# A change to a kernel

A Trainium2 kernel in raw Bass. Each change is traced through the code before it is run; then its result is given, and at the end why.

## The inputs

The reference program's inputs, by name, type and shape:

~~~text
x: float32 [3125, 256]
src: int32 [50000]
dst: int32 [50000]
edge_weight1: float32 [50000, 1]
L0_gnn_mW1: float32 [513, 256]
L0_gnn_mb1: float32 [256]
L0_gnn_ln_g: float32 [256]
L0_gnn_ln_b: float32 [256]
L0_gnn_mW2: float32 [256, 256]
L0_gnn_mb2: float32 [256]
L0_gnn_uW1: float32 [512, 256]
L0_gnn_ub1: float32 [256]
L0_gnn_uW2: float32 [256, 256]
L0_gnn_ub2: float32 [256]
L0_mix_Wqkv: float32 [1536, 256]
L0_mix_Wout: float32 [256, 512]
L0_mix_bout: float32 [256]
L0_ffn_gamma: float32 [256]
L0_ffn_beta: float32 [256]
L0_ffn_Wr: float32 [256, 8]
L0_ffn_br: float32 [8]
L0_ffn_W1: float32 [8, 256, 512]
L0_ffn_b1: float32 [8, 512]
L0_ffn_W2: float32 [8, 512, 256]
L0_ffn_b2: float32 [8, 256]
~~~

## The kernel

This version passes the check below. Parts that the changes do not touch are left out, as marked.

~~~python
import concourse.bass as bass
from concourse import mybir
from contextlib import ExitStack
# ... lines 4 to 9 stand in the diff
ALU = mybir.AluOpType
ACT = mybir.ActivationFunctionType
AX = mybir.AxisListType
# ... lines 13 to 15 left out
class Steps:
    def __init__(self, engine, semaphore):
        self.engine, self.semaphore, self.count, self.turns = engine, semaphore, 0, None
    def did(self, instruction):
        instruction.then_inc(self.semaphore, 1)
        self.count += 1
    def join(self):
        self.engine.wait_ge(self.semaphore, self.count if self.turns is None else self.turns + self.count)
# ... lines 24 to 28 left out
def gps_layer(nc, x, src, dst, edge_weight1, mW1, mb1, ln_g, ln_b, mW2, mb2, uW1, ub1, uW2, ub2,
              Wqkv, Wout, bout, gamma, beta, Wr, br, W1, b1, W2, b2, out):
    N, D = x.shape
    E = src.shape[0]
    NP = 125
    NB = N // NP
    EC = E // NP
    KD = D // 128
    G = 2
    UE = 128 * G
# ... lines 39 to 44 stand in the diff
    PLACES = RUNS * CHUNK
    UNIT_CHUNKS = UE // CHUNK
    UNITS = ((E + NB * GROUPS * (CHUNK - 1)) // CHUNK + NB * (UNIT_CHUNKS - 1)) // UNIT_CHUNKS
    TILES = UNITS * G
    CHUNKS = UNITS * UNIT_CHUNKS
    LOADS = 4
    LT = TILES // LOADS
# ... lines 52 to 55 left out
    NE, _, HID = W1.shape
    HC = HID // 128
    TOPK = 2
# ... lines 59 to 68 stand in the diff
    with ctx:
        def sem(name):
            return ctx.enter_context(nc.semaphore(name))
        base = (nc.sbuf_base + 31) // 32 * 32
        place, size_of, filled, cursor = {}, {}, {}, [base]
        def region(name, size):
            place[name], size_of[name], filled[name] = cursor[0], size, 0
            cursor[0] += (size + 31) // 32 * 32
# ... lines 77 to 83 stand in the diff
        def inside(name, shape, dt, owner):
            t = at(name, shape, dt, owner, filled[owner])
            filled[owner] += nbytes(shape, dt)
            assert filled[owner] <= size_of[owner], (owner, name, filled[owner])
            return t
        NODE = NB * D * 4
# ... lines 90 to 100 left out
        res = at("res_t", [128, NB, D], F32, "res")
        xn = at("xn_t", [128, NB, D], F32, "blocks")
        agg = at("agg_t", [128, NB, D], F32, "blocks")
        xnT = at("xnT_t", [128, NB, KD, 128], F32, "turned")
# ... lines 105 to 110 stand in the diff
            t = at(name, shape, dt, owner, early[0])
            early[0] += nbytes(shape, dt)
            return t
        src_i, dst_i = (first_use(n, [128, EC], I32) for n in ("src_i_t", "dst_i_t"))
        d2_f, src_f, row_f, place_f = (first_use(n, [128, EC], F32) for n in ("d2_f_t", "src_f_t", "row_f_t", "place_f_t"))
# ... lines 116 to 151 stand in the diff
        wout_nat = at("wout_nat_t", [128, KD, NQ], F32, "work", 28672)
        dst_stage = [at(f"dst_stage{i}", [128, D], F32, "work", 1024 * i) for i in range(2)]
        kv_sq = at("kv_sq_t", [128, 2 * NQ], F32, "work", 2048)
# ... lines 155 to 184 left out
        BATCH = 5
# ... lines 186 to 206 left out
        iota = s("iota", [128, 256])
        earlier = s("earlier", [128, 128])
# ... lines 209 to 230 left out
        wmean = at("wmean", [128, KD * 2 * HEADS], F32, "work", 15360)
        lb_bc = at("lb_bc_t", [128, KD, 128], F32, "work", 17408)
        shift = at("shift_t", [128, D], F32, "work", 18432)
# ... lines 234 to 239 stand in the diff
        fence = s("fence", [1, TURN])
        nw_t = s("nw_t", [128, 2, G])
# ... lines 242 to 282 left out
        def bank(b, n=512, rows=128, first=0):
            return ps[0:rows, b, first:first + n]
        edges_in, x_in, mw1_in, bw_in = sem("edges_in"), sem("x_in"), sem("mw1_in"), sem("bw_in")
        wmix_in, small_in, upd_w_in, uw1_in = sem("wmix_in"), sem("small_in"), sem("upd_w_in"), sem("uw1_in")
        zeros_out, recs_in = sem("zeros_out"), sem("recs_in")
        consts, fills, sort_consts = sem("consts"), sem("fills"), sem("sort_consts")
        dve_step, act_step, pool_step = sem("dve_step"), sem("act_step"), sem("pool_step")
# ... lines 290 to 301 stand in the diff
        kv_ps, sq_sb, v_sb, ss_ok, kvsd_ok, kn_ok, dots_ps = (sem(n) for n in (
            "kv_ps", "sq_sb", "v_sb", "ss_ok", "kvsd_ok", "kn_ok", "dots_ps"))
        wrg_ok, router_ps, logit0_ok, hpre_ps, mixed_ps, mixed_ok, hpre_sb = (sem(n) for n in (
            "wrg_ok", "router_ps", "logit0_ok", "hpre_ps", "mixed_ps", "mixed_ok", "hpre_sb"))
        wkv_centered, diag_ok, mixP_ps, mixP_sb, mixG_ps, mixG_sb = (sem(n) for n in (
            "wkv_centered", "diag_ok", "mixP_ps", "mixP_sb", "mixG_ps", "mixG_sb"))
        row_in = [sem(f"row_in{k}") for k in range(TURN)]
        hot_ready, hotT_ps, hotT_sb, pre_ps, pre_sb, msg1_sb, msg1n_sb = (sem(n) for n in (
            "hot_ready", "hotT_ps", "hotT_sb", "pre_ps", "pre_sb", "msg1_sb", "msg1n_sb"))
        hot_weight, rstd_ok, newton_step = sem("hot_weight"), sem("rstd_ok"), sem("newton_step")
        msg1T_ps, msg1T_sb, msg1T_lo_sb, w2_split, msg2_ps, msg2_sb, sum_ps, sum_sb = (sem(n) for n in (
            "msg1T_ps", "msg1T_sb", "msg1T_lo_sb", "w2_split", "msg2_ps", "msg2_sb", "sum_ps", "sum_sb"))
        aggT_ps, aggT_sb, hid_ps, hid_pre, hid_sb, upd_ps, x2_ok = (sem(n) for n in (
            "aggT_ps", "aggT_sb", "hid_ps", "hid_pre", "hid_sb", "upd_ps", "x2_ok"))
        var2_ok, sd2_ok, rstd2_ok, xm_ok, x2T_ps, x2T_sb, logit_ps = (sem(n) for n in (
            "var2_ok", "sd2_ok", "rstd2_ok", "xm_ok", "x2T_ps", "x2T_sb", "logit_ps"))
        gap_ok, exp_ok, hotk_ok, route_ps, tile_ok = (sem(n) for n in (
            "gap_ok", "exp_ok", "hotk_ok", "route_ps", "tile_ok"))
        token_ok, xm_out, total_in, list_ok, list_read, list_ps, rows_ok = (sem(n) for n in (
            "token_ok", "xm_out", "total_in", "list_ok", "list_read", "list_ps", "rows_ok"))
        w1_in, w2_in = sem("w1_in"), sem("w2_in")
        slot_in = [sem(f"slot_in{k}") for k in range(4)]
        added = [sem(f"added{i}") for i in range(2)]
        total_zero, gate_ok, sz_sb = sem("total_zero"), sem("gate_ok"), sem("sz_sb")
        sum_in, sum_ok = [sem(f"sum_in{g}") for g in range(5)], sem("sum_ok")
        sxT_ps, sxT_sb, sh_ps, sh_pre, sh_sb, shT_ps, shT_lead, shT_sb, sy_ps, sy_sb = (sem(n) for n in (
# ... lines 328 to 334 stand in the diff
        LAST = UNITS + 9
        PEEL = (UNITS // TURN - 1) * TURN
# ... lines 337 to 346 left out
        def after(engine, semaphore, count):
            if not isinstance(count, int) or count > 0:
                engine.wait_ge(semaphore, count)
# ... lines 350 to 379 left out
        def _(sp):
            sp.dma_start(src_i[0:NP, :], src.rearrange("(p c) -> p c", p=NP)).then_inc(src_in, 16)
            sp.dma_start(dst_i[0:NP, :], dst.rearrange("(p c) -> p c", p=NP)).then_inc(edges_in, 16)
            sp.dma_start(d2_f[0:NP, :], edge_weight1.rearrange("(p c) a -> p (c a)", p=NP)).then_inc(edges_in, 16)
# ... lines 384 to 390 stand in the diff
            sp.dma_start(bw[0:1, :], mb1.rearrange("(a n) -> a n", a=1)).then_inc(bw_in, 16)
            sp.dma_start(bw[1:2, :], mW1[2 * D:2 * D + 1, :]).then_inc(bw_in, 16)
            sp.dma_start(w2c_raw[:], mW2.rearrange("(k p) n -> p k n", p=128)).then_inc(small_in, 16)
            with nc.allow_non_contiguous_dma("vectors of 256 values, one value a partition"):
                for t, v in ((g_col, ln_g), (b_col, ln_b), (ub1_col, ub1), (gamma_col, gamma), (beta_col, beta)):
                    sp.dma_start(t[:], v.rearrange("(k p) -> p k", p=128)).then_inc(small_in, 16)
                sp.dma_start(mb2_bc[:], mb2.partition_broadcast(128)).then_inc(small_in, 16)
                sp.dma_start(wr_sb[:], Wr.rearrange("(k p) e -> p k e", p=128)).then_inc(small_in, 16)
                sp.dma_start(br_bc[:], br.partition_broadcast(128)).then_inc(small_in, 16)
            sp.dma_start(bias_bc[:], ub2.partition_broadcast(128)).then_inc(upd_w_in, 16)
            sp.dma_start(bout_bc[:], bout.partition_broadcast(128)).then_inc(upd_w_in, 16)
# ... lines 402 to 409 stand in the diff
                  .then_inc(recs_in, 16)
            sp.dma_start(flat(totals[1]).rearrange("p (a b) -> p a b", b=125),
                         zero_chunks[:, 0:125].unsqueeze(1).broadcast_to([128, N * D // 128 // 125, 125]))\
              .then_inc(total_zero, 16)
            for t in range(NB):
                sp.wait_ge(dst_sb, t + 1)
# ... lines 416 to 418 left out
            sp.wait_ge(mixG_sb, KD)
            sp.dma_start(uw1_sb[:], uW1.rearrange("(k p) n -> p k n", p=128)).then_inc(uw1_in, 16)
            sp.wait_ge(pre_ps, UNITS)
            for e in range(NE):
                sp.dma_start(w1_sb[:, e], W1[e].rearrange("(k p) h -> p k h", p=128)).then_inc(w1_in, 16)
            sp.dma_start(b1_bc[:].rearrange("p e h -> p (e h)"),
                         b1.rearrange("e h -> (e h)").partition_broadcast(128)).then_inc(w1_in, 16)
            sp.wait_ge(x2_ok, NB)
            for e in range(NE):
                sp.dma_start(w2_sb[:, e], W2[e].rearrange("(k p) n -> p k n", p=128)).then_inc(w2_in, 16)
            sp.dma_start(b2_bc[:].rearrange("p e n -> p (e n)"),
                         b2.rearrange("e n -> (e n)").partition_broadcast(128)).then_inc(w2_in, 16)
            sp.dma_start(totals[0][0:N].rearrange("(p t) d -> p t d", p=NP), res[0:NP]).then_inc(total_in, 16)
            for i in range(2):
                sp.wait_ge(added[i], 8 * SLOT_TILES)
            for g in range(5):
                F = slice(PART * g, PART * (g + 1))
                sp.dma_start(sum_a[:, F], flat(totals[0])[:, F]).then_inc(sum_in[g], 16)
            for g in range(5):
                F = slice(PART * g, PART * (g + 1))
                sp.wait_ge(sum_ok, g + 1)
                sp.dma_start(flat(out)[:, F], sum_a[:, F]).then_inc(stored, 16)
            sp.wait_ge(stored, 80)
        @block.gpsimd
        def _(pool):
            st = Steps(pool, pool_step)
            st.did(pool.iota(iota[:], [[1, 256]], channel_multiplier=0, allow_small_or_imprecise_dtypes=True))
            st.did(pool.memset(ident[:], 0.0))
# ... lines 447 to 452 stand in the diff
            pool.affine_select(out=earlier[:], in_=ones[:], compare_op=ALU.is_gt, fill=0.0, base=0,
                               pattern=[[1, 128]], channel_multiplier=-1).then_inc(consts, 1)
            st.did(pool.affine_select(out=bw_sel[:], in_=ones[0:2, :], compare_op=ALU.is_ge, fill=0.0, base=0,
                                      pattern=[[1, 128]], channel_multiplier=-NP))
            st.join()
            pool.affine_select(out=bw_sel[:], in_=bw_sel[:], compare_op=ALU.is_ge, fill=0.0, base=NP - 1,
                               pattern=[[-1, 128]], channel_multiplier=NP).then_inc(consts, 1)
            pool.memset(eps2_col[:], EPS * EPS).then_inc(consts, 1)
# ... lines 461 to 479 stand in the diff
                               pattern=[[0, GROUPS]], channel_multiplier=1).then_inc(sort_consts, 1)
            pool.iota(run_of[:], [[1, RUN_ROWS]], channel_multiplier=0,
# ... lines 482 to 490 stand in the diff
            for g in range(GROUPS):
                pool.wait_ge(sort_ok, g + 1)
                pool.wait_ge(chunk_ok, g + 1)
                for j in range(RUNS):
# ... lines 495 to 501 stand in the diff
            HALF = TURN // 2
            LATER = 3
# ... lines 504 to 538 left out
            pool.iota(token[:], [[0, TOPK], [1, NB]], base=1, channel_multiplier=NB,
                      allow_small_or_imprecise_dtypes=True).then_inc(token_ok, 1)
            pool.iota(spare_row[:], [[0, 1]], base=N + 1, channel_multiplier=1,
                      allow_small_or_imprecise_dtypes=True).then_inc(token_ok, 1)
# ... lines 543 to 564 left out
                fetch(n + AHEAD)
        @block.tensor
# ... lines 567 to 573 stand in the diff
                    m = turn(bank(4 - 2 * c + q // 4, 128, first=q % 4 * 128), wkv_nat[:, q, c * 128:c * 128 + 128], 128)
                m.then_inc(wT_ps, 1)
            for j in range(QC):
# ... lines 577 to 602 stand in the diff
                              group_d[0:NB + 1, :], start=True, stop=True).then_inc(prep_ps, 1)
                    pe.wait_ge(prep_ok, UNITS_LE_OK)
                    pe.matmul(bank(6, UNITS, rows=1), ones[0:NB, 0:1], unit_le[0:NB, :], start=True, stop=True)\
                      .then_inc(prep_ps, 1)
# ... lines 607 to 625 stand in the diff
            pe.wait_ge(wrg_ok, 1)
            for k in range(KD):
# ... lines 628 to 698 left out
                                  start=(j == 0), stop=(j == QC - 1))
                m.then_inc(mixG_ps, 1)
# ... lines 701 to 710 stand in the diff
            for c, blocks in enumerate(CH):
                t0, nb = blocks[0], len(blocks)
# ... lines 713 to 897 left out
        def stage_dst(act, t):
            act.wait_ge(tab_ps, t + 1)
            if t >= 2:
                act.wait_ge(dst_out[t % 2], 16 * (t // 2))
            act.activation(dst_stage[t % 2][0:NP, :], bank(4 + t % 2, D, rows=NP), ACT.Copy).then_inc(dst_sb, 1)
# ... lines 903 to 908 stand in the diff
            A(wkvT[:, 1, :], ps[:, 2:4, :].rearrange("p a n -> p (a n)"), ACT.Copy).then_inc(wT_sb, 1)
            act.wait_ge(wT_ps, 3)
            A(woutT[:].rearrange("p j n -> p (j n)"), ps[:, 0:2, :].rearrange("p a n -> p (a n)"), ACT.Copy)\
                .then_inc(wT_sb, 1)
            act.wait_ge(sort_consts, N_SORT)
            act.wait_ge(prep_ok, BOUNDS_OK)
# ... lines 915 to 931 stand in the diff
            for t in range(NB):
                act.wait_ge(xnT_ps, t + 1)
                A(xnT[:, t, :, 0:NP], bank(t % 2, KD * NP).rearrange("p (k n) -> p k n", k=KD), ACT.Copy)\
# ... lines 935 to 938 left out
            for t in range(NB):
# ... lines 940 to 943 left out
                A(kv_sq[0:NP, :], ps[0:NP, b:b + 2, :].rearrange("p a n -> p (a n)"), ACT.Square).then_inc(sq_sb, 1)
                if t >= 2:
                    act.wait_ge(dots_ps, t - 1)
                A(v_n[t % 2][0:NP, :], ps[0:NP, b + 1, :], ACT.Copy).then_inc(v_sb, 1)
                act.wait_ge(ss_ok, t + 1)
                A(kv_ss[0:NP, :], kv_ss[0:NP, :], ACT.Sqrt, bias=eps_col[0:NP, :], scale=1.0 / HD).then_inc(kvsd_ok, 1)
# ... lines 950 to 952 left out
            for c in range(KD):
                act.wait_ge(mixG_ps, c + 1)
                A(mixG[:, c, :], bank(2 + c, D), ACT.Copy, scale=1.0 / N).then_inc(mixG_sb, 1)
# ... lines 956 to 963 stand in the diff
                for f in range(KD):
                    m = A(xnT[:, blocks[0]:blocks[0] + len(blocks), f, 0:NP],
# ... lines 966 to 968 left out
            def edge_step(n, k):
                m_ = n - 6
                if here(m_, UNITS):
# ... lines 972 to 974 left out
                    A(msg1T_f[:, k % 2], bank(3 + k % 2, 128, first=SPLIT), ACT.Copy).then_inc(msg1T_sb, 1)
                m_ = n - 5
                kk = (k - 5) % TURN
                if here(m_, UNITS):
                    act.wait_ge(rstd_ok, m_ // 2 + 1 if isinstance(m_, int) else pairs + (k - 5) // 2 + 1)
                    after(act, msg1T_ps, m_ - 1)
                    for j in range(G):
                        m = A(msg1n[:, (k + 1) % 2, j, :], msg1[:, kk, j, :], ACT.Identity,
                              bias=nw_b[:, kk, j:j + 1], scale=nw_y[:, kk, j:j + 1])
# ... lines 984 to 999 left out
            pairs = 0
            for n in range(-1, TURN):
                edge_step(n, n % TURN)
            with act.Fori(1, UNITS // TURN - 1) as i:
                pairs = TURN // 2 * i
# ... lines 1005 to 1041 left out
            def slots_step(n, k):
                m_ = n - 3
                if here(m_, SLOT_TILES):
# ... lines 1045 to 1048 left out
                    A(slot_z[(k + 1) % 2][:], slot_y[(k + 1) % 2][:], ACT.Copy,
                      scale=gate_now[:, (k + 3) % 4:(k + 3) % 4 + 1]).then_inc(sz_sb, 1)
                m_ = n + 1
                if here(m_, SLOT_TILES):
                    act.wait_ge(sxT_ps, m_ + 1)
                    after(act, sh_ps, m_ - 1)
                    for c in range(KD):
                        m = A(slot_xT[(k + 1) % 2][:, c, :], bank(0, 128, first=c * 128), ACT.Identity,
                              bias=beta_col[:, c:c + 1], scale=gamma_col[:, c:c + 1])
# ... lines 1058 to 1081 left out
        def _(dve):
            st = Steps(dve, dve_step)
            def step(ins):
                st.did(ins)
# ... lines 1086 to 1091 stand in the diff
            step(dve.tensor_scalar(row_f[R], row_f[R], ROUND, None, ALU.add))
            step(dve.tensor_scalar(row_f[R], row_f[R], -ROUND, None, ALU.add))
# ... lines 1094 to 1104 stand in the diff
            step(dve.tensor_tensor_scan(cum_f[B], count_f[B], count_f[B], 0.0, ALU.add, ALU.bypass))
            by_group = lambda t: t[B].rearrange("p (g c) -> p g c", c=GC)
            step(dve.tensor_tensor(count_f[B], cum_f[B], count_f[B], ALU.subtract))
# ... lines 1108 to 1111 left out
            dve.tensor_copy(nw_t[B, 0, 0:1], group_k[B, 0:1]).then_inc(prep_ok, 1)
# ... lines 1113 to 1116 left out
            dve.tensor_copy(nw_t[B, 0, 0:1], unit_n[B]).then_inc(prep_ok, 1)
            step(dve.tensor_tensor_scan(first_k[B], group_k[B], group_k[B], 0.0, ALU.add, ALU.bypass))
            step(dve.tensor_tensor(first_k[B], first_k[B], group_k[B], ALU.subtract))
            step(dve.tensor_tensor(group_c[B], group_c[B], first_k[B], ALU.add))
# ... lines 1121 to 1128 stand in the diff
            dve.wait_ge(prep_ps, FIRST_PS)
            units = bank(6, 1, rows=NB + 1, first=EC)
            dve.scalar_tensor_tensor(group_d[C], units.broadcast_to([NB + 1, GROUPS]), float(UNIT_CHUNKS), group_c[C],
# ... lines 1132 to 1171 stand in the diff
            land(GROUPS - 1)
            dve.wait_ge(small_in, 16 * SMALL)
# ... lines 1174 to 1182 left out
            dve.memset(nw_t[:], 0.0).then_inc(wrg_ok, 1)
# ... lines 1184 to 1226 left out
            for t in range(NB):
# ... lines 1228 to 1239 left out
                dve.tensor_tensor(k_n[t % 2][R].rearrange("p (h d) -> p h d", d=HD),
                                  ps[R, b, :].rearrange("p (h d) -> p h d", d=HD),
                                  kv_rs[R].unsqueeze(2).broadcast_to([NP, HEADS, HD]), ALU.mult).then_inc(kn_ok, 1)
# ... lines 1243 to 1246 left out
            st.did(dve.tensor_copy(pair(k_n[0][0:HD, :])[:, :, 0:HD], pair(bank(6, rows=HD))[:, :, 0:HD]))
            st.did(dve.tensor_copy(pair(k_n[0][HD:128, :])[:, :, HD:128], pair(ps[HD:128, 6, :])[:, :, HD:128]))
# ... lines 1249 to 1254 stand in the diff
            blk = {}
            nw = Steps(dve, newton_step)
# ... lines 1257 to 1283 left out
            def edge_step(n, k, turn_rows):
# ... lines 1285 to 1290 left out
                if here(m_, UNITS):
                    after(dve, sum_ps, m_ - TURN + 1)
                    rows = recs[:, bass.ds(G * m_, G), 1:2]
# ... lines 1294 to 1443 left out
            for g in range(KT // BATCH):
                if g >= 2:
                    dve.wait_ge(list_read, g - 1)
                C = slice(BATCH * g, BATCH * g + BATCH)
                wide = lambda v, n: v[R, C].unsqueeze(2).broadcast_to([NP, BATCH, n])
# ... lines 1449 to 1527 left out
~~~

## The check

Each version is built for the chip and then run in the instruction-level simulator with its race detector on. The run must end, and the outputs must be finite and agree with the reference within bounds. A version can fail by a data race, a semaphore race, a deadlock, NaN or inf, wrong values, a read of memory that it has not written, or a refusal by the build. The simulator fills memory that was never written with NaN and refuses most reads of bytes that still belong to an earlier tile. The race detector takes semaphore waits and drains, with what follows from them, as order. Queue order serves between TensorE's matmuls and transposes, except in the row-tile case below; on another engine it does not order a compute instruction's write after an earlier compute instruction's read, whatever the distance. It also counts as data races, when nothing orders them, two engines on one PSUM bank and 32-partition quadrant, reads included; two matmuls from different row tiles of one tiling mode into one bank and quadrant; and two Pool instructions in which different Q7 cores both read or both write the same 16 partitions, the cores being counted from each operand's start partition. A wait on an engine's compute instruction covers its earlier compute instructions. Most reads of SBUF or PSUM bytes last written under another tensor's name are refused, padding included.

## Change 1, to the kernel above

~~~diff
--- before.py
+++ after.py
@@ -4,6 +4,7 @@
 F32 = mybir.dt.float32
 F32R = mybir.dt.float32r
 F16 = mybir.dt.float16
+BF16 = mybir.dt.bfloat16
 I32 = mybir.dt.int32
 U32 = mybir.dt.uint32
 U16 = mybir.dt.uint16
@@ -39,6 +40,9 @@
     TURN = 10
     CHUNK = 4
     GC = 25
+    GP = (GC + 1) // 2
+    FIELDS = 3
+    PIECES = 6
     GROUPS = EC // GC
     RUNS = -(-(NP * GC + NB * (CHUNK - 1)) // (CHUNK * 128))
     RUN_ROWS = 128 * RUNS
@@ -59,10 +63,10 @@
     SLOT_TILES = (TOPK * N + NE * 127) // 128
     KT = TOPK * NB
     HR = NP + 2
-    assert EC % GC == 0 and TILES % LOADS == 0 and LT <= 128 and CHUNK * RUN_ROWS <= 4096
+    assert EC % GC == 0 and TILES % LOADS == 0 and LT <= 128 and CHUNK * RUN_ROWS <= 4096 and NP + 2 <= 128
     assert NP * NB == N and NP * EC == E and SLOT_TILES % 2 == 0 and D == 256
     dst_table = nc.dram_tensor("dst_table", [N, D], F32).ap()
-    sorted_edges = nc.dram_tensor("sorted_edges", [2 * CHUNKS + GROUPS * RUN_ROWS, 4 * CHUNK], F32).ap()
+    sorted_edges = nc.dram_tensor("sorted_edges", [2 * CHUNKS + GROUPS * RUN_ROWS, FIELDS * CHUNK], F32).ap()
     xm_table = nc.dram_tensor("xm_table", [N, D], F32).ap()
     totals = [nc.dram_tensor(f"total{i}", [N + 128, D], F32).ap() for i in range(2)]
     ctx = ExitStack()
@@ -77,7 +81,7 @@
         def at(name, shape, dt, owner, byte=0):
             return nc.alloc_sbuf_tensor_at(name, shape, dt, offset=place[owner] + byte)
         def nbytes(shape, dt):
-            n = {F16: 2, U16: 2}.get(dt, 4)
+            n = {F16: 2, BF16: 2, U16: 2}.get(dt, 4)
             for k in shape[1:]:
                 n *= k
             return (n + 31) // 32 * 32
@@ -105,6 +109,7 @@
         src_hi = at("src_hi_t", [128, NB, D], F32R, "src_hi")
         src_lo = at("src_lo_t", [128, NB, D], F32R, "src_lo")
         recs = at("recs_t", [128, TILES, 4], F32, "edges")
+        recs_r = at("recs_r_t", [128, TILES, 4], F32R, "edges")
         onehot = at("onehot_t", [128, NB, EC], F16, "turned")
         early = [0]
         def first_use(name, shape, dt, owner="blocks"):
@@ -116,36 +121,47 @@
         place_i, place_j = (first_use(n, [128, EC], I32) for n in ("place_i_t", "place_j_t"))
         blk_h = first_use("blk_h_t", [128, EC], F16)
         run_of = first_use("run_of_t", [32, RUN_ROWS], F32)
-        reached = first_use("reached_t", [32, 2, RUN_ROWS], F32)
-        zero_chunks = first_use("zero_chunks_t", [128, CHUNKS * 4 * CHUNK // 128 // 8], F32)
+        reached_f = first_use("reached_f_t", [32, RUN_ROWS], F32)
+        reached = first_use("reached_t", [32, 2, RUN_ROWS], BF16)
+        zero_chunks = first_use("zero_chunks_t", [128, CHUNKS * FIELDS * CHUNK // 128 // 8], F32)
         assert early[0] <= NODE
         early[0] = 20000
         count_f, cum_f = (first_use(n, [32, EC], F32, "turned") for n in ("count_f_t", "cum_f_t"))
-        from_f = first_use("from_f_t", [32, EC], F32R, "turned")
+        from_f = first_use("from_f_t", [32, EC], F32, "turned")
+        from_i, from_j = (at(n, [32, EC], I32, "work", 8256 + 1600 * i) for i, n in enumerate(("from_i_t", "from_j_t")))
+        from_h = at("from_h_t", [32, 2, EC], F16, "work", 11456)
         group_n, group_k, group_o, group_d, group_c, first_k = (
             first_use(n, [32, GROUPS], F32, "turned")
             for n in ("group_n_t", "group_k_t", "group_o_t", "group_d_t", "group_c_t", "first_k_t"))
-        group_i = first_use("group_i_t", [32, GROUPS], I32, "turned")
+        group_i, group_j = (first_use(n, [32, GROUPS], I32, "turned") for n in ("group_i_t", "group_j_t"))
+        group_h = first_use("group_h_t", [32, GROUPS, 2], BF16, "turned")
         unit_n = first_use("unit_n_t", [32, 1], F32, "turned")
         unit_i = first_use("unit_i_t", [32, 1], I32, "turned")
         unit_e = first_use("unit_e_t", [32, 1], F32, "turned")
         half_col = first_use("half_col_t", [32, 1], F32, "turned")
         assert early[0] <= NODE
-        earlier_h = at("earlier_h_t", [128, 128], F16, "src_lo")
-        pick_h = at("pick_h_t", [128, 2 * NB - 1], F16, "src_lo", 256)
-        spread_f = at("spread_f_t", [32, NB * NP], F32, "src_hi")
-        spread = at("spread_t", [32, NB * NP], F32R, "src_lo", 384)
-        unit_le = at("unit_le_t", [32, UNITS], F32, "src_lo", 12928)
-        backward = at("backward_t", [32, 32], F32, "src_lo", 13952)
-        assert 2 * NODE >= 2 * GC * 4 * (128 + 4 * PLACES) + GC * 4 * PLACES
-        lane_hot_e = at("lane_hot_e_t", [128, 2, GC, 128], F32R, "src_hi")
-        place_val = at("place_val_t", [128, 2, GC, 4, PLACES], F32R, "src_hi", 2 * GC * 512)
-        place_hot = at("place_hot_t", [128, GC, PLACES], F32, "src_hi", 2 * GC * 512 + 2 * GC * 16 * PLACES)
-        lane_e, place_e, dst_e, row_e = (at(n, [128, EC], F32, "work", 1600 * i)
-                                         for i, n in enumerate(("lane_e_t", "place_e_t", "dst_e_t", "row_e_t")))
-        w_hi_e, w_lo_e = (at(n, [128, EC], F32R, "work", 1600 * (4 + i)) for i, n in enumerate(("w_hi_e_t", "w_lo_e_t")))
-        sort_sb = at("sort_sb_t", [128, GROUPS, RUNS, CHUNK, 4], F32, "edges")
-        table_in = at("table_in_t", [128, LOADS, 512], F32, "work", 20480)
+        earlier_h = at("earlier_h_t", [128, 128], F16, "src_lo", 16384)
+        pick_h = at("pick_h_t", [128, 2 * NB - 1], F16, "src_lo", 16640)
+        unit_le = at("unit_le_t", [32, UNITS], F32, "src_lo", 14336)
+        backward = at("backward_t", [32, 32], F32, "src_lo", 15360)
+        sorting = [0]
+        def sort_use(name, shape, dt):
+            t = at(name, shape, dt, "src_hi", sorting[0])
+            sorting[0] += nbytes(shape, dt)
+            assert sorting[0] <= NODE + 14336
+            return t
+        lane_hot_e = sort_use("lane_hot_e_t", [128, 2, GP, 128, 2], BF16)
+        place_val = sort_use("place_val_t", [128, 2, GP, PIECES, PLACES, 2], BF16)
+        place_hot = sort_use("place_hot_t", [128, GP, PLACES, 2], BF16)
+        part_w = sort_use("part_w_t", [128, PLACES], F32)
+        pieces = sort_use("pieces_t", [128, 2, PIECES, PLACES], F32)
+        pairs_f = at("pairs_f_t", [128, 128, 2], F32, "work", 14336)
+        pair_iota = at("pair_iota_t", [128, 128, 2], BF16, "work", 15360)
+        rest_f = at("rest_f_t", [128, EC], F32, "work", 6656)
+        edge_h = at("edge_h_t", [128, PIECES + 2, GROUPS, 2 * GP], BF16, "work")
+        lane_h, place_h, dst_hi_h, dst_lo_h, row_h, w1_h, w2_h, w3_h = (edge_h[:, i] for i in range(PIECES + 2))
+        sort_sb = at("sort_sb_t", [128, GROUPS, RUNS, CHUNK, FIELDS], F32, "edges")
+        table_in = at("table_in_t", [128, LOADS, FIELDS * 128], F32, "work", 20480)
         bias_bc = at("bias_bc_t", [128, D], F32, "work", 32768)
         bout_bc = at("bout_bc_t", [128, D], F32, "work", 33792)
         wkv_nat = at("wkv_nat_t", [128, 2 * QC, D], F32, "work", 20480)
@@ -234,6 +250,7 @@
         beta_bc = at("beta_bc_t", [128, KD, 128], F32, "work", 14336)
         chunk_to = s("chunk_to", [128, GROUPS, RUNS], I32)
         run_row = s("run_row", [128, RUNS])
+        run_to = s("run_to", [128, RUNS])
         token = s("token", [128, TOPK * NB])
         spare_row = s("spare_row", [128, 1])
         stage_idx = s("stage_idx", [128, 2, TURN], I32)
@@ -290,12 +307,13 @@
         wT_ps, wT_sb = sem("wT_ps"), sem("wT_sb")
         src_in, onehot_ok, place_ps, placed, prep_ps, prep_ok = (sem(n) for n in (
             "src_in", "onehot_ok", "place_ps", "placed", "prep_ps", "prep_ok"))
+        from_in = sem("from_in")
         COUNTS_PS, STARTS_PS, FIRST_PS, RUNS_D_PS, UNITS_PS = range(1, 6)
         CHUNKS_OK, UNITS_N_OK, FROM_OK, RUNS_D_OK, UNITS_LE_OK, BOUNDS_OK, UNITS_OK = range(1, 8)
         reached_ok, sort_in, sort_ps, sort_ok, chunk_ps, chunk_ok = (sem(n) for n in (
             "reached_ok", "sort_in", "sort_ps", "sort_ok", "chunk_ps", "chunk_ok"))
         scattered, table_ps = sem("scattered"), sem("table_ps")
-        table_sb = sem("table_sb")
+        table_sb, w_lo_ok = sem("table_sb"), sem("w_lo_ok")
         var_ok, sd_ok, xn_ok, xnT_ps, xnT_sb = sem("var_ok"), sem("sd_ok"), sem("xn_ok"), sem("xnT_ps"), sem("xnT_sb")
         pads_ok, tab_ps, tab_sb, dst_sb = sem("pads_ok"), sem("tab_ps"), sem("tab_sb"), sem("dst_sb")
         dst_out = [sem(f"dst_out{i}") for i in range(2)]
@@ -328,7 +346,8 @@
             "sxT_ps", "sxT_sb", "sh_ps", "sh_pre", "sh_sb", "shT_ps", "shT_lead", "shT_sb", "sy_ps", "sy_sb"))
         w2_lead_ok, w2_rest_ok = sem("w2_lead_ok"), sem("w2_rest_ok")
         stored = sem("stored")
-        N_CONST, N_FILL, N_SORT = 4, 1, 6
+        N_CONST, N_FILL, N_SORT = 4, 1, 5
+        SORT_IN = 2 + PIECES
         N_DST = [(NB + 1) // 2, NB // 2]
         SMALL = 9
         CH = [list(range(t, min(t + 4, NB))) for t in range(0, NB, 4)]
@@ -384,7 +403,6 @@
             sp.dma_start(wkv_nat[:], Wqkv[NQ:3 * NQ, :].rearrange("(q p) c -> p q c", p=128)).then_inc(wmix_in, 16)
             sp.dma_start(wout_nat[:], Wout.rearrange("(o p) f -> p o f", p=128)).then_inc(wmix_in, 16)
             sp.dma_start(wq_nat[:], Wqkv[0:NQ, :].rearrange("(q p) c -> p q c", p=128)).then_inc(wmix_in, 16)
-            sp.dma_start(res[0:NP], x.rearrange("(p t) d -> p t d", p=NP)).then_inc(x_in, 16)
             for k in range(KD):
                 sp.dma_start(mw1_sb[:, k], mW1[0:2 * D, :].rearrange("(a k p) n -> k p a n", a=2, p=128)[k])\
                   .then_inc(mw1_in, 16)
@@ -402,8 +420,10 @@
             sp.dma_start(uw2_sb[:], uW2.rearrange("(k p) n -> p k n", p=128)).then_inc(upd_w_in, 16)
             sp.wait_ge(fills, N_FILL)
             sp.dma_start(sorted_edges[0:CHUNKS].rearrange("(p a b) f -> p a (b f)", p=128, a=8),
-                         zero_chunks[:].unsqueeze(1).broadcast_to([128, 8, CHUNKS * 4 * CHUNK // 128 // 8]))\
+                         zero_chunks[:].unsqueeze(1).broadcast_to([128, 8, CHUNKS * FIELDS * CHUNK // 128 // 8]))\
               .then_inc(zeros_out, 16)
+            sp.wait_ge(from_in, 32)
+            sp.dma_start(res[0:NP], x.rearrange("(p t) d -> p t d", p=NP)).then_inc(x_in, 16)
             def load_table():
                 sp.wait_ge(scattered, 16 * GROUPS * RUNS)
                 sp.dma_start(table_in[0:LT], sorted_edges[0:CHUNKS].rearrange("(g p q) f -> p g (q f)", g=LOADS, p=LT))\
@@ -447,6 +467,7 @@
             st.did(pool.memset(ones[:], 1.0))
             st.did(pool.memset(eps_col[:], EPS))
             pool.memset(zero_chunks[:], 0.0).then_inc(fills, 1)
+            st.did(pool.memset(edge_h[:, :, :, GC:2 * GP], 0.0))
             st.join()
             pool.affine_select(out=ident[:], in_=ident[:], compare_op=ALU.not_equal, fill=1.0, base=0,
                                pattern=[[-1, 128]], channel_multiplier=1).then_inc(consts, 1)
@@ -461,19 +482,18 @@
             one_h = pool.memset(earlier_h[:], 1.0)
             st.did(one_h)
             st.did(pool.memset(pick_h[:], 0.0))
-            st.did(pool.memset(spread_f[:], 1.0))
+            st.did(pool.iota(pairs_f[:], [[1, 128], [0, 2]], channel_multiplier=0,
+                             allow_small_or_imprecise_dtypes=True))
             st.did(pool.memset(half_col[:], 0.5))
             st.did(pool.iota(group_c[:], [[RUN_ROWS, GROUPS]], base=CHUNKS, channel_multiplier=0,
                              allow_small_or_imprecise_dtypes=True))
             st.did(pool.memset(group_k[:], 0.0))
             st.did(pool.memset(unit_n[:], 0.0))
             st.join()
-            pool.affine_select(out=earlier_h[:], in_=earlier_h[:], compare_op=ALU.is_gt, fill=0.0, base=0,
-                               pattern=[[1, 128]], channel_multiplier=-1).then_inc(sort_consts, 1)
+            st.did(pool.affine_select(out=earlier_h[:], in_=earlier_h[:], compare_op=ALU.is_gt, fill=0.0, base=0,
+                                      pattern=[[1, 128]], channel_multiplier=-1))
             pool.affine_select(out=pick_h[:], in_=pick_h[:], compare_op=ALU.not_equal, fill=1.0, base=1 - NB,
                                pattern=[[1, 2 * NB - 1]], channel_multiplier=0).then_inc(sort_consts, 1)
-            st.did(pool.affine_select(out=spread_f[:], in_=spread_f[:], compare_op=ALU.is_ge, fill=0.0, base=0,
-                                      pattern=[[1, NB * NP]], channel_multiplier=-NP))
             st.did(pool.affine_select(out=backward[:], in_=ident[0:32, 0:32], compare_op=ALU.not_equal, fill=-1.0, base=-1,
                                       pattern=[[1, 32]], channel_multiplier=-1))
             pool.affine_select(out=group_c[:], in_=group_c[:], compare_op=ALU.is_ge, fill=0.0, base=-NB,
@@ -482,9 +502,13 @@
                       allow_small_or_imprecise_dtypes=True).then_inc(sort_consts, 1)
             pool.iota(run_row[:], [[128, RUNS]], channel_multiplier=1,
                       allow_small_or_imprecise_dtypes=True).then_inc(sort_consts, 1)
-            st.join()
-            pool.affine_select(out=spread[:], in_=spread_f[:], compare_op=ALU.is_ge, fill=0.0, base=NP - 1,
-                               pattern=[[-1, NB * NP]], channel_multiplier=NP).then_inc(sort_consts, 1)
+            st.did(pool.tensor_copy(pair_iota[:], pairs_f[:]))
+            st.join()
+            st.did(pool.affine_select(out=earlier_h[:], in_=earlier_h[:], compare_op=ALU.is_ge, fill=64.0, base=NP - 1,
+                                      pattern=[[0, 128]], channel_multiplier=-1))
+            st.join()
+            pool.affine_select(out=earlier_h[:], in_=earlier_h[:], compare_op=ALU.is_ge, fill=1.0, base=NP,
+                               pattern=[[0, 128]], channel_multiplier=-1).then_inc(sort_consts, 1)
             def carry_wait(k):
                 st.did(pool.tensor_tensor(fence[:, k:k + 1], eps_col[0:1, :], eps_col[0:1, :], ALU.add))
             pool.wait_ge(zeros_out, 16)
@@ -495,7 +519,7 @@
                     pool.indirect_dma_start(
                         out=sorted_edges, out_offset=bass.IndirectOffsetOnAxis(chunk_to[:, g, j:j + 1], 0),
                         in_=sort_sb[:, g, j].rearrange("p c f -> p (c f)"), in_offset=None).then_inc(scattered, 16)
-            pool.wait_ge(table_sb, LOADS)
+            pool.wait_ge(w_lo_ok, LOADS)
             pool.wait_ge(mixG_sb, KD)
             for i in range(2):
                 pool.wait_ge(dst_out[i], 16 * N_DST[i])
@@ -567,7 +591,19 @@
         def _(pe):
             def turn(out_, in_, rows):
                 return pe.transpose(out_, in_, ident[0:rows, 0:rows])
+            pe.wait_ge(sort_consts, N_SORT)
+            for b in range(NB):
+                pe.wait_ge(onehot_ok, b + 1)
+                m = pe.matmul(bank(6, EC, rows=NB), pick_h[0:NP, NB - 1 - b:2 * NB - 1 - b], onehot[0:NP, b, :],
+                              start=(b == 0), stop=(b == NB - 1))
+            m.then_inc(prep_ps, 1)
             pe.wait_ge(consts, N_CONST)
+            pe.wait_ge(prep_ok, CHUNKS_OK)
+            pe.matmul(bank(7, GROUPS, rows=NB + 1, first=320), earlier[0:NB, 0:NB + 1], group_k[0:NB, :],
+                      start=True, stop=True).then_inc(prep_ps, 1)
+            pe.wait_ge(prep_ok, UNITS_N_OK)
+            pe.matmul(bank(6, 1, rows=NB + 1, first=EC), earlier[0:NB, 0:NB + 1], unit_n[0:NB, :],
+                      start=True, stop=True).then_inc(prep_ps, 1)
             pe.wait_ge(wmix_in, 48)
             for c in range(KD):
                 for q in range(2 * QC):
@@ -577,26 +613,13 @@
                 for o in range(KD):
                     m = turn(bank(j // 2, 128, first=j % 2 * D + o * 128), wout_nat[:, o, j * 128:j * 128 + 128], 128)
             m.then_inc(wT_ps, 1)
-            pe.wait_ge(sort_consts, N_SORT)
-            for b in range(NB):
-                pe.wait_ge(onehot_ok, b + 1)
-                m = pe.matmul(bank(6, EC, rows=NB), pick_h[0:NP, NB - 1 - b:2 * NB - 1 - b], onehot[0:NP, b, :],
-                              start=(b == 0), stop=(b == NB - 1))
-            m.then_inc(prep_ps, 1)
-            pe.wait_ge(prep_ok, CHUNKS_OK)
-            pe.matmul(bank(7, GROUPS, rows=NB + 1, first=320), earlier[0:NB, 0:NB + 1], group_k[0:NB, :],
-                      start=True, stop=True).then_inc(prep_ps, 1)
-            pe.wait_ge(prep_ok, UNITS_N_OK)
-            pe.matmul(bank(6, 1, rows=NB + 1, first=EC), earlier[0:NB, 0:NB + 1], unit_n[0:NB, :],
-                      start=True, stop=True).then_inc(prep_ps, 1)
-            pe.wait_ge(prep_ok, FROM_OK)
+            pe.wait_ge(from_in, 32)
             pe.wait_ge(wT_sb, KD + 1)
             for b in range(NB):
                 if b >= 4:
                     pe.wait_ge(placed, b - 3)
-                pe.matmul(bank(b % 4, EC, rows=NP), earlier_h[0:NP, 0:NP], onehot[0:NP, b, :], start=True, stop=False)
-                pe.matmul(bank(b % 4, EC, rows=NP), spread[0:NB, b * NP:b * NP + NP], from_f[0:NB, :],
-                          start=False, stop=True).then_inc(place_ps, 1)
+                pe.matmul(bank(b % 4, EC, rows=NP), earlier_h[0:HR, 0:NP], onehot[0:HR, b, :], start=True, stop=True)\
+                  .then_inc(place_ps, 1)
                 if b == 3:
                     pe.wait_ge(prep_ok, RUNS_D_OK)
                     pe.matmul(bank(7, GROUPS, rows=NB + 1, first=352), backward[0:NB + 1, 0:NB + 1],
@@ -607,19 +630,19 @@
             pe.wait_ge(placed, NB)
             pe.wait_ge(prep_ok, BOUNDS_OK)
             for g in range(GROUPS):
-                pe.wait_ge(sort_in, 5 * (g + 1))
+                pe.wait_ge(sort_in, SORT_IN * (g + 1))
                 if g >= 2:
                     pe.wait_ge(sort_ok, g - 1)
                     pe.wait_ge(chunk_ok, g - 1)
                 for c in range(GC):
-                    m = pe.matmul(bank(g % 2, 4 * PLACES), lane_hot_e[0:NP, g % 2, c, :],
-                                  place_val[0:NP, g % 2, c].rearrange("p v t -> p (v t)"),
+                    m = pe.matmul(bank(g % 2, PIECES * PLACES), lane_hot_e[0:NP, g % 2, c // 2, :, c % 2],
+                                  place_val[0:NP, g % 2, c // 2].rearrange("p v t b -> p (v t) b")[:, :, c % 2],
                                   start=(c == 0), stop=(c == GC - 1))
                 m.then_inc(sort_ps, 1)
                 pe.wait_ge(reached_ok, g + 1)
                 for j in range(RUNS):
-                    m = pe.matmul(bank(4 + g % 2, 1, first=j), reached[0:NB + 1, g % 2, j * 128:j * 128 + 128],
-                                  group_n[0:NB + 1, g:g + 1], start=True, stop=True)
+                    m = pe.matmul(bank(4 + g % 2, 2, first=2 * j), reached[0:NB + 1, g % 2, j * 128:j * 128 + 128],
+                                  group_h[0:NB + 1, g, :], start=True, stop=True)
                 m.then_inc(chunk_ps, 1)
             pe.wait_ge(sort_ok, GROUPS)
             pe.wait_ge(chunk_ok, GROUPS)
@@ -701,10 +724,10 @@
             pe.wait_ge(recs_in, 16)
             for g in range(LOADS):
                 if g >= 2:
-                    pe.wait_ge(table_sb, g - 1)
-                for v in range(4):
-                    m = turn(bank(6 + g % 2, LT, first=v * LT), table_in[0:LT, g].rearrange("p (e f) -> p f e", f=4)[:, v, :],
-                             LT)
+                    pe.wait_ge(w_lo_ok, g - 1)
+                for v in range(FIELDS):
+                    m = turn(bank(6 + g % 2, LT, first=v * LT),
+                             table_in[0:LT, g].rearrange("p (e f) -> p f e", f=FIELDS)[:, v, :], LT)
                 m.then_inc(table_ps, 1)
             pe.wait_ge(mixG_sb, KD)
             pe.wait_ge(uw1_in, 16)
@@ -903,6 +926,9 @@
         @block.scalar
         def _(act):
             A = act.activation
+            act.wait_ge(prep_ok, FROM_OK)
+            for i in range(2):
+                act.dma_start(onehot[NP + i:NP + i + 1], from_h[0:NB, i, :]).then_inc(from_in, 16)
             act.wait_ge(wT_ps, 1)
             A(wkvT[:, 0, :], ps[:, 4:6, :].rearrange("p a n -> p (a n)"), ACT.Copy).then_inc(wT_sb, 1)
             act.wait_ge(wT_ps, 2)
@@ -915,17 +941,20 @@
             def reach(g):
                 if g >= 2:
                     act.wait_ge(chunk_ps, g - 1)
-                A(reached[0:NB + 1, g % 2], run_of[0:NB + 1], ACT.Sign, bias=group_o[0:NB + 1, g:g + 1]).then_inc(act_step, 1)
+                after(act, reached_ok, g)
+                A(reached_f[0:NB + 1], run_of[0:NB + 1], ACT.Sign, bias=group_o[0:NB + 1, g:g + 1]).then_inc(act_step, 1)
                 act.wait_ge(act_step, g + 1)
-                A(reached[0:NB + 1, g % 2], reached[0:NB + 1, g % 2], ACT.Identity, bias=half_col[0:NB + 1, :], scale=0.5)\
+                A(reached[0:NB + 1, g % 2], reached_f[0:NB + 1], ACT.Identity, bias=half_col[0:NB + 1, :], scale=0.5)\
                     .then_inc(reached_ok, 1)
             reach(0)
             for g in range(GROUPS):
                 if g + 1 < GROUPS:
                     reach(g + 1)
                 act.wait_ge(sort_ps, g + 1)
-                A(sort_sb[:, g].rearrange("p j c f -> p f j c"),
-                  bank(g % 2, 4 * PLACES).rearrange("p (f j c) -> p f j c", f=4, c=CHUNK), ACT.Copy).then_inc(sort_ok, 1)
+                after(act, chunk_ok, g - 1)
+                A(pieces[:, g % 2].rearrange("p v t -> p (v t)"), bank(g % 2, PIECES * PLACES), ACT.Copy)
+                A(sort_sb[:, g, :, :, 1], bank(g % 2, PLACES, first=2 * PLACES).rearrange("p (j c) -> p j c", c=CHUNK),
+                  ACT.Copy).then_inc(sort_ok, 1)
             act.wait_ge(consts, N_CONST)
             act.wait_ge(var_ok, 1)
             A(rstd[0:NP], meanvar[0:NP, :, 1], ACT.Sqrt, bias=eps_col[0:NP, :]).then_inc(sd_ok, 1)
@@ -956,8 +985,10 @@
             act.wait_ge(scattered, 16 * GROUPS * RUNS)
             for g in range(LOADS):
                 act.wait_ge(table_ps, g + 1)
-                A(recs[:, g * LT:g * LT + LT, :].rearrange("p t f -> p f t"),
-                  bank(6 + g % 2, 4 * LT).rearrange("p (f t) -> p f t", f=4), ACT.Copy).then_inc(table_sb, 1)
+                A(recs[:, g * LT:g * LT + LT, 0:2].rearrange("p t f -> p f t"),
+                  bank(6 + g % 2, 2 * LT).rearrange("p (f t) -> p f t", f=2), ACT.Copy)
+                w_hi = recs_r[:, g * LT:g * LT + LT, 2]
+                A(w_hi, bank(6 + g % 2, LT, first=2 * LT), ACT.Copy).then_inc(table_sb, 1)
             act.wait_ge(small_in, 16 * SMALL)
             for c, blocks in enumerate(CH):
                 act.wait_ge(hpre_ps, c + 1)
@@ -1086,6 +1117,8 @@
                 st.join()
             R = slice(0, NP)
             B, C = slice(0, NB), slice(0, NB + 1)
+            by_col = lambda t: t[R].rearrange("p (g c) -> p g c", c=GC)
+            edge = lambda t: t[R, :, 0:GC]
             dve.wait_ge(src_in, 16)
             step(dve.tensor_copy(src_f[R], src_i[R]))
             step(dve.tensor_scalar(row_f[R], src_f[R], 1.0 / NB, 0.5 / NB - 0.5, ALU.mult, ALU.add))
@@ -1094,11 +1127,6 @@
             step(dve.scalar_tensor_tensor(blk_h[R], row_f[R], -float(NB), src_f[R], ALU.mult, ALU.add))
             for b in range(NB):
                 dve.tensor_scalar(onehot[R, b, :], blk_h[R], float(b), None, ALU.is_equal).then_inc(onehot_ok, 1)
-            dve.wait_ge(edges_in, 32)
-            st.did(dve.tensor_copy(dst_e[R], dst_i[R]))
-            st.did(dve.tensor_scalar(row_e[R], row_f[R], 1.0, None, ALU.add))
-            step(dve.tensor_copy(w_hi_e[R], d2_f[R]))
-            st.did(dve.tensor_tensor(w_lo_e[R], d2_f[R], w_hi_e[R].bitcast(F32), ALU.subtract))
             dve.wait_ge(prep_ps, COUNTS_PS)
             dve.wait_ge(sort_consts, N_SORT)
             step(dve.tensor_copy(count_f[B], bank(6, EC, rows=NB)))
@@ -1121,8 +1149,14 @@
             dve.wait_ge(prep_ps, STARTS_PS)
             starts = bank(7, GROUPS, rows=NB + 1, first=320)
             step(dve.scalar_tensor_tensor(group_d[B], starts[B], float(CHUNK), by_group(count_f)[:, :, 0], ALU.mult, ALU.subtract))
-            dve.tensor_tensor(by_group(from_f), by_group(count_f), group_d[B].unsqueeze(2).broadcast_to([NB, GROUPS, GC]),
-                              ALU.add).then_inc(prep_ok, 1)
+            step(dve.tensor_tensor(by_group(from_f), by_group(count_f),
+                                   group_d[B].unsqueeze(2).broadcast_to([NB, GROUPS, GC]), ALU.add))
+            step(dve.tensor_copy(from_i[B], from_f[B]))
+            step(dve.tensor_scalar(from_j[B], from_i[B], 6, None, ALU.logical_shift_right))
+            st.did(dve.tensor_copy(from_h[B, 0], from_j[B]))
+            step(dve.tensor_scalar(from_i[B], from_i[B], 63, None, ALU.bitwise_and))
+            step(dve.tensor_copy(from_h[B, 1], from_i[B]))
+            dve.tensor_copy(nw_t[B, 0, 0:1], from_f[B, 0:1]).then_inc(prep_ok, 1)
             dve.wait_ge(prep_ok, FROM_OK)
             st.did(dve.tensor_scalar(group_o[C], starts, -1.0, 0.5, ALU.mult, ALU.add))
             step(dve.tensor_tensor(group_c[C], group_c[C], starts, ALU.subtract))
@@ -1132,40 +1166,66 @@
                                      ALU.mult, ALU.add).then_inc(prep_ok, 1)
             step(dve.tensor_tensor(unit_e[B], units[B], unit_n[B], ALU.add))
             dve.tensor_scalar(unit_le[B], iota[B, 0:UNITS], unit_e[B], None, ALU.is_ge).then_inc(prep_ok, 1)
+            dve.wait_ge(edges_in, 32)
+            dve.wait_ge(sort_consts, N_SORT)
+            st.did(dve.tensor_scalar(place_i[R], dst_i[R], 63, None, ALU.bitwise_and))
+            st.did(dve.tensor_scalar(place_j[R], dst_i[R], 6, 6, ALU.logical_shift_right, ALU.logical_shift_left))
+            st.did(dve.tensor_copy(edge(w1_h), by_col(d2_f)))
+            st.join()
+            st.did(dve.tensor_copy(edge(dst_lo_h), by_col(place_i)))
+            st.did(dve.tensor_copy(edge(dst_hi_h), by_col(place_j)))
+            st.did(dve.tensor_tensor(by_col(rest_f), by_col(d2_f), edge(w1_h), ALU.subtract))
+            st.did(dve.tensor_scalar(edge(row_h), by_col(row_f), 1.0, None, ALU.add))
+            st.join()
+            step(dve.tensor_copy(edge(w2_h), by_col(rest_f)))
+            step(dve.tensor_tensor(by_col(rest_f), by_col(rest_f), edge(w2_h), ALU.subtract))
+            st.did(dve.tensor_copy(edge(w3_h), by_col(rest_f)))
             for b in range(NB):
                 dve.wait_ge(place_ps, b + 1)
                 after(dve, placed, b)
                 dve.copy_predicated(place_f[R], onehot[R, b, :].bitcast(U16), bank(b % 4, EC, rows=NP)).then_inc(placed, 1)
                 if b == 4:
                     dve.wait_ge(prep_ps, RUNS_D_PS)
-                    step(dve.tensor_copy(group_n[C], bank(7, GROUPS, rows=NB + 1, first=352)))
-                    dve.tensor_copy(nw_t[C, 0, 0:1], group_n[C, 0:1]).then_inc(prep_ok, 1)
+                    step(dve.tensor_copy(group_i[C], bank(7, GROUPS, rows=NB + 1, first=352)))
+                    step(dve.tensor_scalar(group_j[C], group_i[C], 255, None, ALU.bitwise_and))
+                    step(dve.tensor_tensor(group_i[C], group_i[C], group_j[C], ALU.subtract))
+                    st.did(dve.tensor_copy(group_h[C, :, 0], group_i[C]))
+                    step(dve.tensor_copy(group_h[C, :, 1], group_j[C]))
+                    dve.tensor_copy(nw_t[C, 0, 0:1], group_i[C, 0:1]).then_inc(prep_ok, 1)
                     dve.wait_ge(prep_ps, UNITS_PS)
                     step(dve.tensor_scalar(unit_blk[:], bank(6, UNITS, rows=1), float(NB - 1), None, ALU.min))
                     dve.memset(nw_t[:], 1.0).then_inc(prep_ok, 1)
             dve.wait_ge(placed, NB)
             step(dve.tensor_copy(place_i[R], place_f[R]))
             step(dve.tensor_scalar(place_j[R], place_i[R], 2, 127, ALU.logical_shift_right, ALU.bitwise_and))
-            step(dve.tensor_copy(lane_e[R], place_j[R]))
+            step(dve.tensor_copy(edge(lane_h), by_col(place_j)))
             step(dve.tensor_scalar(place_j[R], place_i[R], 9, 2, ALU.logical_shift_right, ALU.logical_shift_left))
             step(dve.tensor_scalar(place_i[R], place_i[R], CHUNK - 1, None, ALU.bitwise_and))
-            step(dve.tensor_tensor(place_e[R], place_i[R], place_j[R], ALU.add))
+            step(dve.tensor_tensor(edge(place_h), by_col(place_i), by_col(place_j), ALU.add))
             def land(g):
+                dve.wait_ge(sort_ok, g + 1)
+                piece = lambda v: pieces[:, g % 2, v].rearrange("p (j c) -> p j c", c=CHUNK)
+                st.did(dve.tensor_tensor(sort_sb[:, g, :, :, 0], piece(0), piece(1), ALU.add))
+                step(dve.tensor_tensor(part_w[:].rearrange("p (j c) -> p j c", c=CHUNK), piece(3), piece(4), ALU.add))
+                st.did(dve.tensor_tensor(sort_sb[:, g, :, :, 2], part_w[:].rearrange("p (j c) -> p j c", c=CHUNK),
+                                         piece(5), ALU.add))
                 dve.wait_ge(chunk_ps, g + 1)
-                dve.tensor_tensor(chunk_to[:, g], bank(4 + g % 2, RUNS), run_row[:], ALU.add).then_inc(chunk_ok, 1)
+                ends = bank(4 + g % 2, 2 * RUNS).rearrange("p (j h) -> p j h", h=2)
+                st.did(dve.tensor_tensor(run_to[:], ends[:, :, 0], run_row[:], ALU.add))
+                st.join()
+                dve.tensor_tensor(chunk_to[:, g], ends[:, :, 1], run_to[:], ALU.add).then_inc(chunk_ok, 1)
+            st.join()
             for g in range(GROUPS):
                 if g >= 2:
                     dve.wait_ge(sort_ps, g - 1)
-                Q = slice(GC * g, GC * g + GC)
-                wide = lambda v, n: v[R, Q].unsqueeze(2).broadcast_to([NP, GC, n])
-                dve.tensor_tensor(lane_hot_e[R, g % 2], iota[R, 0:128].unsqueeze(1).broadcast_to([NP, GC, 128]),
-                                  wide(lane_e, 128), ALU.is_equal).then_inc(sort_in, 1)
-                after(dve, sort_in, 5 * g)
-                step(dve.tensor_tensor(place_hot[R], iota[R, 0:PLACES].unsqueeze(1).broadcast_to([NP, GC, PLACES]),
-                                       wide(place_e, PLACES), ALU.is_equal))
-                for v, value in enumerate((dst_e, row_e, w_hi_e, w_lo_e)):
-                    value = value if v < 2 else value[:].bitcast(F32)
-                    dve.tensor_tensor(place_val[R, g % 2, :, v], place_hot[R], wide(value, PLACES), ALU.mult)\
+                pairs = lambda v, n: v[R, g].rearrange("p (a b) -> p a b", b=2).unsqueeze(2).broadcast_to([NP, GP, n, 2])
+                iota_of = lambda n: pair_iota[R, 0:n].unsqueeze(1).broadcast_to([NP, GP, n, 2])
+                dve.tensor_tensor(lane_hot_e[R, g % 2], iota_of(128), pairs(lane_h, 128), ALU.is_equal).then_inc(sort_in, 1)
+                after(dve, sort_in, SORT_IN * g)
+                dve.tensor_tensor(place_hot[R], iota_of(PLACES), pairs(place_h, PLACES), ALU.is_equal).then_inc(sort_in, 1)
+                dve.wait_ge(sort_in, SORT_IN * g + 2)
+                for v, value in enumerate((dst_hi_h, dst_lo_h, row_h, w1_h, w2_h, w3_h)):
+                    dve.tensor_tensor(place_val[R, g % 2, :, v], place_hot[R], pairs(value, PLACES), ALU.mult)\
                        .then_inc(sort_in, 1)
                 if g:
                     land(g - 1)
@@ -1249,6 +1309,11 @@
             st.join()
             dve.memset(agg[:], 0.0).then_inc(diag_ok, 1)
             dve.wait_ge(diag_ok, 1)
+            for g in range(LOADS):
+                dve.wait_ge(table_sb, g + 1)
+                T = slice(g * LT, g * LT + LT)
+                dve.tensor_tensor(recs_r[:, T, 3], bank(6 + g % 2, LT, first=2 * LT), recs[:, T, 2], ALU.subtract)\
+                   .then_inc(w_lo_ok, 1)
             for t in range(NB):
                 dve.wait_ge(mixed_ps, t + 1)
                 dve.tensor_tensor(res[R, t, :], res[R, t, :], bank(t % 2, D, rows=NP), ALU.add).then_inc(mixed_ok, 1)
~~~

### Trace

1. Hunks in order.
- `BF16`; constants `GP = 13`, `FIELDS = 3`, `PIECES = 6`; `sorted_edges` rows shrink to 12 words.
- `recs_r` (F32R) aliases `recs` in "edges".
- New layout: `reached_f`, bf16 `reached`, `from_i/j/h`, `group_h`, the `sort_use` tensors, `pairs_f`, `pair_iota`, `rest_f`, `edge_h`, `run_to`; `spread` removed.
- Semaphores `from_in`, `w_lo_ok`; `N_SORT = 5`, `SORT_IN = 8`.
- SP: the `x` load moves behind `from_in`.
- Pool: pad memset of `edge_h`, `pair_iota`, rows 125 and 126 of `earlier_h`; waits `w_lo_ok`.
- PE: prep matmuls (banks 6, 7) move ahead of the transposes; place matmul over `HR = 127` rows; bf16 sort matmuls; three transposes per load.
- ACT: two DMAs into `onehot[125:127]`; new `reach`; copies into `pieces`, `sort_sb`, `recs`, `recs_r`.
- DVE: splits into pieces, new `land`, `w_lo` from banks 6/7.

2. Sizes. `early[0] = 20000` with the 1600-byte strides gives `onehot` = NB·EC·2, EC = 400, NB = 25, NODE = 25600, GROUPS = 16. RUNS = ceil(3200/512) = 7, PLACES = 28, RUN_ROWS = 896. `PIECES * PLACES` = 168 columns fits a bank. CHUNKS: (50000 + 1200)//4 = 12800, plus 25·63 = 14375, //64 = 224 units, CHUNKS = 14336, TILES = 448, LT = 112.

3. Layout. `sort_use`: 13312 + 17472 + 1472 + 128 + 1344 = 33728, below 39936. In "work": `edge_h` 8·16·26·2 = 6656, `rest_f` 6656–8256, `from_i` 8256, `from_j` 9856, `from_h` 11456–13056, `pairs_f` 14336, `pair_iota` 15360–15872. All are disjoint. In "src_lo": `unit_le` 14336–15232, `backward` 15360, `earlier_h` 16384–16640, `pick_h` 16640. In "blocks": 8·1600 + 800 + 3584 + 3584 + 3584 + 672 = 25024 ≤ 25600. `group_j`, `group_h` add 128 bytes to "turned": 20000 + 4800 + 384 + 128 + 64 + 128 = 25504 ≤ 25600.

4. `sort_consts`. Increments: `pick_h`, `group_c`, `run_of`, `run_row`, last `earlier_h` select: 5, equal to `N_SORT`. The three `earlier_h` selects have `st.join()` between them. `pair_iota` reads `pairs_f` after a join. The select with `base=NP - 1` fills rows above 124 with 64; `base=NP` fills rows above 125 with 1. Row 125 is 64 and row 126 is 1, which match `from_j` (shift 6) and `from_i & 63`.

5. `from_in`. DVE raises FROM_OK after joins that cover both `from_h` halves. ACT waits for it, then issues two DMAs of 10000 elements, 25×400 into one partition each. PE waits `from_in` 32, both in full. The reordered PE needs CHUNKS_OK and UNITS_N_OK, which DVE gives after COUNTS_PS; FROM_OK needs STARTS_PS, issued before the transposes. No cycle forms. The DMAs write partitions 125 and 126, while DVE writes and reads 0–124. The transposes use banks 4, 5, 2, 3, 0, 1, away from 6 and 7.

6. `edge_h`. Pool writes column 25 before its first `st.join()`; DVE's wait on `sort_consts` covers it. DVE writes columns 0–24 of each field, joined before the group loop. `dst` ≤ 3124 splits into a multiple of 64 and 0–63, both exact in bf16; `row + 1` ≤ 125 is exact; three bf16 pieces carry 24 bits of the weight. The pad column is built into pair 12, but the matmul only runs `c` up to 24.

7. `sort_in`. Eight increments per group. For g = 1, `place_hot` is rewritten after `sort_in` ≥ 8, covering the six reads of g = 0; the multiplies wait for 10. PE waits 8(g+1), last 128. The counts agree.

8. `reach`. `reached_f` is rewritten after `reached_ok` ≥ g, the previous Identity; `reached[g % 2]` after `chunk_ps` ≥ g−1. Both writes are held by these waits.

9. `pieces` and `land`. ACT at g = 2 waits `chunk_ok` ≥ 1, the last DVE instruction of `land(0)`, which covers its reads of `pieces[:, 0]`. `sort_ok` on the second copy covers the first. `part_w` is read in `land(g)` before an `st.join()` and rewritten in `land(g+1)`. `run_to` is read by the `chunk_to` add of `land(g-1)`, which raises only `chunk_ok`. Is its rewrite in `land(g)` ordered? Before it stands `step(... part_w ...)`, whose join waits on a later DVE instruction and so covers the earlier add. `chunk_ok` for g follows `st.join()`, so Pool's scatter sees fields 0 and 2. Cycle check: `land(g)` needs `sort_ok` g+1, which needs `chunk_ok` g−1, given by `land(g-2)` earlier in DVE order.

10. Banks 4/5 get seven `start=True` matmuls of two columns; each overwrites its own columns, and clearing bits leaves data, as the Trainium skill's "PSUM — Partial Sum Buffer" states. `group_h` splits into a multiple of 256 and a low byte; values stay under 2·14336 + 14336 in size, below 256·256, so both are exact.

11. Banks 6/7 at the table stage. ACT reads bank 6 for g = 0 and raises `table_sb`; DVE waits for it, then reads bank 6. ACT at g = 1 reads bank 7. PE at g = 2 waits `w_lo_ok` ≥ 1 before writing bank 6, and ACT at g = 2 follows `table_ps` 3. DVE's last reads (g = 2, 3) precede its `mixed_ok` work. The next PE use of banks 6/7 is in lines left out. Before the change ACT was the last reader; now DVE is, and it raises `w_lo_ok` just as ACT raised `table_sb`. DVE reaches this loop after `diag_ok` and before its `mixed_ok` work; PE reaches the table loop after `mixG_ps` and before `CH`, so `w_lo_ok` needs nothing that PE issues later.

12. Tensor names. ACT writes `w_hi = recs_r[:, g * LT:g * LT + LT, 2]`, under the name `recs_r_t`. DVE then reads `recs[:, T, 2]`, under the name `recs_t`, a separate allocation at the same offset. Does anything write field 2 under `recs_t`? ACT's other copy now covers `recs[..., 0:2]` only; the old four-field copy is gone. At g = 0 the bytes at offset 8 of every 16-byte record were last written as `recs_r_t`. The check refuses most reads of bytes last written under another tensor's name. The removed code avoided this with `w_hi_e[R].bitcast(F32)` on one tensor. The read is ordered by `table_sb`, so no race hides it, and it occurs on every schedule.

13. Operand legality. `recs_r` as F32R output of ACT and DVE is 4-byte and aligned. The stride-2 bf16 matmul operands start at byte 0 or 2, element-aligned, as the Trainium skill's "SBUF — State Buffer" requires. `nw_t` from int32 `group_i` is a converting copy. The ACT DMAs do not cast: F16 to F16. Each DVE operation has at most one PSUM input.

14. Weighing. Counts, space and the printed orderings close. The fault of step 12 is certain: the first `w_lo` subtraction reads `recs` field 2, written only as `recs_r`. A build refusal of a new operand, or a race in the sort stage, would come earlier, but no printed line establishes one. The forecast is a refused read of another tensor's bytes.

Verdict before the run: it reads memory that it has not written, or goes out of bounds (chance of passing: 10 in 100).

### Result

The version read memory that it had not written, or went out of bounds.

~~~text
RuntimeError: Attempt to read data for sbuf tensor recs_t_55 (id: 13) accessed memory that's potentially conflicting with
  - recs_r_t_56 (line 82, 
~~~

## Trying a fix

Step 12 found it. The message's reader `recs_t_55` (id 13) is `recs[:, T, 2]`; its conflicting `recs_r_t_56` is ACT's `w_hi`; the text is cut after "line 82,". One bitcast view for `recs_r` mends both writes, field 3 included, under the name that readers use.

~~~diff
--- before.py
+++ after.py
@@ -110,5 +110,5 @@
         src_lo = at("src_lo_t", [128, NB, D], F32R, "src_lo")
         recs = at("recs_t", [128, TILES, 4], F32, "edges")
-        recs_r = at("recs_r_t", [128, TILES, 4], F32R, "edges")
+        recs_r = recs[:].bitcast(F32R)
         onehot = at("onehot_t", [128, NB, EC], F16, "turned")
         early = [0]
~~~

All four fields are now written and read as one tensor, while both outputs keep the F32R type, so `w_hi` is still rounded before the subtraction. No offset or count changes. Slicing a bitcast view as an output is the small new risk. The larger one lies in left-out lines: a reader of field 3, or a TensorE reuse of banks 6 and 7, may still be ordered only by ACT and not by `w_lo_ok`. Chance of passing: 72 in 100.

The patched version passed the check.

The run confirms that one name for the record bytes ends the refusal and that no later fault shows in the simulator; it was not run on a chip. Addresses, dtypes, data and waits stay as they were, so the patch quiets the check while the program does the same. Nothing is given up. The message names the two tensors but no instruction; that the refused read is DVE's `recs[:, T, 2]` follows from the printed code. That readers of field 3 use `recs` was a guess at left-out lines, as were the forecast's ordering risks.

## Why change 1 failed

The rule comes from the check: most reads of bytes last written under another tensor's name are refused, even where a semaphore orders them. Before the change, one ACT copy wrote all four fields under `recs`. By the code, only the checker objects: both names address the same bytes and `table_sb` orders the read after the write, so the failing version and the patched one move the same data (not run on a chip).

The trace in hindsight. The forecast was right, and step 12 decided it. Step 2 inferred EC = 400 and NB = 25 from offsets, and CHUNKS = 14336 from them. Step 11 left the next PE use of banks 6/7 to left-out lines. The build accepted the new operands, and the patched version keeps the sort stage and the bank 6/7 waits, which settles step 14's doubts for the simulator only.

To carry over. When a change allocates a second tensor over the same SBUF bytes to give some fields another dtype, list for each field the name it is written under and the name it is read under; a `bitcast` view of one tensor keeps the two equal.
